# Mixture phase: the engine that issues the expert output tile stores to `slots_y`, and the waits that go with it

A Trainium2 kernel in raw Bass, reviewed for correctness before it was run.

## The reference

~~~python
import numpy as np
import jax
import jax.numpy as jnp
def _softmax(x, axis=-1):
    return jax.nn.softmax(x, axis=axis)
def _gelu(x):
    return jax.nn.gelu(x, approximate=True)
def _silu(x):
    return jax.nn.silu(x)
def _sigmoid(x):
    return jax.nn.sigmoid(x)
def _layernorm(x, axis=-1, eps=1e-05):
    m = jnp.mean(x, axis=axis, keepdims=True)
    v = jnp.var(x, axis=axis, keepdims=True)
    return (x - m) / jnp.sqrt(v + eps)
def _scatter_add(tgt, idx, src, axis=0):
    return tgt.at[idx].add(src)
def _segment_sum(src, seg, n):
    return jax.ops.segment_sum(src, seg, n)
kernel_name = 'mk_seq_postln_d1_jaxref_r4_d1227e'
def setup_inputs(seed: int=0):
    np.random.seed(seed)
    _w = jnp.asarray
    def _L0_attn_setup():
        import jax, jax.numpy as jnp
        import numpy as np
        import math
        N_HEAD = 16
        N_EMBD = 512
        HEAD_DIM = 128
        N_LAYER = 24
        EPS = 1e-05
        def _get_alibi_slopes(n_heads):
            def pow2(n):
                start = 2 ** (-2 ** (-(math.log2(n) - 3)))
                return [start * start ** i for i in range(n)]
            if math.log2(n_heads).is_integer():
                return pow2(n_heads)
            c = 2 ** math.floor(math.log2(n_heads))
            s = pow2(c)
            extra = _get_alibi_slopes(2 * c)
            return s + extra[0::2][:n_heads - c]
        ALIBI_SLOPES = jnp.asarray(np.array(_get_alibi_slopes(N_HEAD), dtype=np.float32))
        def rmsnorm(x, w, eps=EPS):
            xf = x.astype(jnp.float32)
            out = xf * jax.lax.rsqrt(jnp.mean(xf * xf, axis=-1, keepdims=True) + eps)
            return (out * w.astype(jnp.float32)).astype(x.dtype)
        key = jax.random.key(seed)
        ks = jax.random.split(key, 8)
        B, T, C, H, D = (2, 512, N_EMBD, N_HEAD, HEAD_DIM)
        sc = 1.0 / math.sqrt(C)
        proj_std = 0.5 / math.sqrt(C) / math.sqrt(N_LAYER)
        return {'x': jax.random.normal(ks[0], (B, T, C), jnp.float32), 'Wq': jax.random.normal(ks[1], (C, H * D), jnp.float32) * sc, 'Wk': jax.random.normal(ks[2], (C, H * D), jnp.float32) * sc, 'Wv': jax.random.normal(ks[3], (C, H * D), jnp.float32) * sc, 'Wproj': jax.random.normal(ks[4], (H * D, C), jnp.float32) * proj_std, 'q_rms_w': jnp.ones((D,), jnp.float32), 'k_rms_w': jnp.ones((D,), jnp.float32), 'subln_w': jnp.ones((D,), jnp.float32)}
    _L0_attn_in = _L0_attn_setup()
    def _L0_ffn_setup():
        import jax, jax.numpy as jnp
        import numpy as np
        NUM_EXPERTS = 8
        TOP_K = 2
        key = jax.random.key(seed)
        k1, k2, k3, k4 = jax.random.split(key, 4)
        B, T, C, E, D = (4, 512, 512, NUM_EXPERTS, 512)
        scale = 0.02
        return {'x': jax.random.normal(k1, (B, T, C), dtype=jnp.float32), 'w_router': jax.random.normal(k2, (C, E), dtype=jnp.float32) * scale, 'w_fc': jax.random.normal(k3, (E, C, D), dtype=jnp.float32) * scale, 'w_proj': jax.random.normal(k4, (E, D, C), dtype=jnp.float32) * scale}
    _L0_ffn_in = _L0_ffn_setup()
    _d = {'L0_attn_x': _L0_attn_in['x'], 'L0_attn_Wq': _L0_attn_in['Wq'], 'L0_attn_Wk': _L0_attn_in['Wk'], 'L0_attn_Wv': _L0_attn_in['Wv'], 'L0_attn_Wproj': _L0_attn_in['Wproj'], 'L0_attn_q_rms_w': _L0_attn_in['q_rms_w'], 'L0_attn_k_rms_w': _L0_attn_in['k_rms_w'], 'L0_attn_subln_w': _L0_attn_in['subln_w'], 'L0_ffn_w_router': _L0_ffn_in['w_router'], 'L0_ffn_w_fc': _L0_ffn_in['w_fc'], 'L0_ffn_w_proj': _L0_ffn_in['w_proj']}
    _x0 = _d['L0_attn_x']
    _d['L0_attn_x'] = jax.random.normal(jax.random.fold_in(jax.random.key(seed), 1), (4, 512, 512), dtype=_x0.dtype)
    del _x0
    return _d
def reference(L0_attn_x, L0_attn_Wq, L0_attn_Wk, L0_attn_Wv, L0_attn_Wproj, L0_attn_q_rms_w, L0_attn_k_rms_w, L0_attn_subln_w, L0_ffn_w_router, L0_ffn_w_fc, L0_ffn_w_proj):
    def _L0_attn_ref(x, Wq, Wk, Wv, Wproj, q_rms_w, k_rms_w, subln_w):
        import jax, jax.numpy as jnp
        import numpy as np
        import math
        N_HEAD = 16
        N_EMBD = 512
        HEAD_DIM = 128
        N_LAYER = 24
        EPS = 1e-05
        def _get_alibi_slopes(n_heads):
            def pow2(n):
                start = 2 ** (-2 ** (-(math.log2(n) - 3)))
                return [start * start ** i for i in range(n)]
            if math.log2(n_heads).is_integer():
                return pow2(n_heads)
            c = 2 ** math.floor(math.log2(n_heads))
            s = pow2(c)
            extra = _get_alibi_slopes(2 * c)
            return s + extra[0::2][:n_heads - c]
        ALIBI_SLOPES = jnp.asarray(np.array(_get_alibi_slopes(N_HEAD), dtype=np.float32))
        def rmsnorm(x, w, eps=EPS):
            xf = x.astype(jnp.float32)
            out = xf * jax.lax.rsqrt(jnp.mean(xf * xf, axis=-1, keepdims=True) + eps)
            return (out * w.astype(jnp.float32)).astype(x.dtype)
        B, T, C = x.shape
        H, D = (N_HEAD, HEAD_DIM)
        q = (x @ Wq).reshape(B, T, H, D)
        k = (x @ Wk).reshape(B, T, H, D)
        v = (x @ Wv).reshape(B, T, H, D)
        q = rmsnorm(q, q_rms_w)
        k = rmsnorm(k, k_rms_w)
        idx = jnp.arange(T)
        dist = jnp.maximum(idx[:, None] - idx[None, :], 0).astype(jnp.float32)
        bias = -dist[None, :, :] * ALIBI_SLOPES[:, None, None]
        causal = idx[:, None] >= idx[None, :]
        scale = 1.0 / math.sqrt(D)
        scores = jnp.einsum('bthd,bshd->bhts', q, k) * scale + bias[None]
        scores = jnp.where(causal[None, None], scores, -jnp.inf)
        attn = jax.nn.softmax(scores, axis=-1)
        y = jnp.einsum('bhts,bshd->bhtd', attn, v)
        y = rmsnorm(y, subln_w)
        y = y.transpose(0, 2, 1, 3).reshape(B, T, H * D)
        return y @ Wproj
    def _L0_ffn_ref(x, w_router, w_fc, w_proj):
        import jax, jax.numpy as jnp
        import numpy as np
        NUM_EXPERTS = 8
        TOP_K = 2
        B, T, C = x.shape
        E = w_fc.shape[0]
        x_flat = x.reshape(-1, C)
        N = x_flat.shape[0]
        router_logits = x_flat @ w_router
        top_vals, top_idx = jax.lax.top_k(router_logits, TOP_K)
        probs = jax.nn.softmax(top_vals, axis=-1)
        rows = jnp.arange(N)[:, None]
        w_tok = jnp.zeros((N, E), dtype=x.dtype).at[rows, top_idx].add(probs)
        h = jnp.einsum('nc,ecd->ned', x_flat, w_fc)
        h = jnp.square(jax.nn.relu(h))
        y = jnp.einsum('ned,edc->nec', h, w_proj)
        out = jnp.einsum('nec,ne->nc', y, w_tok)
        return out.reshape(B, T, C)
    x = L0_attn_x
    x = _layernorm(x + _L0_attn_ref(x, L0_attn_Wq, L0_attn_Wk, L0_attn_Wv, L0_attn_Wproj, L0_attn_q_rms_w, L0_attn_k_rms_w, L0_attn_subln_w), axis=-1)
    x = _layernorm(x + _L0_ffn_ref(x, L0_ffn_w_router, L0_ffn_w_fc, L0_ffn_w_proj), axis=-1)
    return x
_drawn_inputs = setup_inputs
def setup_inputs(seed=0):
    import zlib
    import numpy as np
    out = dict(_drawn_inputs(seed))
    spreads = {'L0_attn_q_rms_w': (1.0, 0.2),
     'L0_attn_k_rms_w': (1.0, 0.2),
     'L0_attn_subln_w': (1.0, 0.2)}
    factors = {}
    for name, (base, spread) in spreads.items():
        noise = np.random.default_rng([zlib.crc32(name.encode()), seed]).standard_normal(out[name].shape)
        drawn = base * np.exp(spread * noise) if base else spread * noise
        out[name] = jnp.asarray(drawn.astype(out[name].dtype))
    for name, factor in factors.items():
        out[name] = (out[name] * factor).astype(out[name].dtype)
    return out
~~~

## The kernel before

This version passed the check below.

Parts that the change does not touch are left out, as marked.

~~~python
from contextlib import ExitStack
import numpy as np
import concourse.bass as bass
from concourse import mybir
dt = mybir.dt
F32, F32R = dt.float32, dt.float32r
ALU = mybir.AluOpType
ACT = mybir.ActivationFunctionType
AX = mybir.AxisListType
P = 128
QB = 4
QP = P // QB
B, T, C = 4, 512, 512
H, D = 16, 128
EPS = 1e-5
NT = B * T // P
TB = T // P
CT = C // P
HG = 4
NHG = H // HG
GW = HG * D
MASKED = 1e30
GROUP_SLOPE = 2.0 ** (-HG / 2)
E = 8
F = 512
FT = F // P
SLOT_TILES = 2 * NT + E - 1
REGION_TILES = NT + 1
SPARE_TILE = E * REGION_TILES
X_CLEARED = 2
HEAD_STEP = 9
HEAD = 2
HEAD_LOADS = {HEAD_STEP: (0, 0), HEAD_STEP + 1: (0, 1), HEAD_STEP + 2: (1, 0), HEAD_STEP + 3: (1, 1)}
HEAD_SPLITS = {HEAD_STEP + 2: (0, 1), HEAD_STEP + 3: (2, 3), HEAD_STEP + 4: (4, 5), HEAD_STEP + 5: (6, 7)}
WHOLE = 2.0 ** 23
HALF_TILE = (P - 1) / (2.0 * P)
WB = 24
RAW = 8
W_ROUNDS = NHG * CT
YB = 4
# ... lines 41 to 50 left out
def load_blocks(sp, dst, y_scratch, tile, done):
    for b in range(QB):
        at = tile * (QB * (NHG + 1)) + b * (NHG + 1) + 1
        rows = y_scratch[at:at + NHG, :, :] if isinstance(tile, int) else y_scratch[bass.ds(at, NHG), :, :]
        sp.dma_start(dst[b * QP:(b + 1) * QP, :, :].rearrange("p g (a c) -> p (g a) c", a=QB),
                     rows.rearrange("g (a j) c -> j (g a) c", a=QB)).then_inc(done, 16)
def one(ap):
    return ap.rearrange("p o c -> p (o c)")
def rows_of(ap):
    return ap.rearrange("o p c -> (o p) c")
def attention_phase(nc, sem, x_t, w_all, qk_w, consts, y_scratch, ident, w_raw, w_hi, w_lo, early_loaded, subln_d, subln, yn,
                    w_last, out_first, seam, zeros_d, slots_x, slots_y, x_cleared, y_cleared, kept, early):
    ident_d, dist_d, slopes_d = consts
    x_raw, kn, q_store, ksq, qsq = kept
# ... lines 65 to 67 left out
    with ctx:
        def sb(name, shape, dtype=F32):
            return ctx.enter_context(nc.sbuf_tensor(name, shape, dtype))
# ... lines 71 to 94 left out
        def ps(name):
            return ctx.enter_context(nc.psum_tensor(name, [P, GW], F32))
# ... lines 97 to 128 left out
        FIRST = ((1, 0), (0, CT), (2, 0))
        last_it = its - 1
        LAST_STEP = its * TB - 1
# ... lines 132 to 135 left out
        def _(sp):
            for b in range(2):
                sp.nop(nofuse=True).then_inc(y_stored[b], 16)
            first = w_all[0:CT, :, :].rearrange("c p (m j) -> m p c j", m=3)
            sp.dma_start(x_raw[:, 0, :], x_t[0]).then_inc(x_loaded[0], 16)
# ... lines 141 to 160 left out
            def body(it, last):
                sp.wait_ge(w_ready, it * 3 + 3 * (CT - 1) + 1)
                sp.dma_start(w_raw[:, bass.ds(raw_block(it, 0), 3), :].rearrange("p m j -> p (m j)"),
                             rows_of(w_all[bass.ds(it + CT, 1), :, :])).then_inc(w_loaded, 16)
                for i in range(TB):
                    if last:
# ... lines 167 to 176 left out
                    if not last:
                        sp.wait_ge(x_ready, it * TB + i + 3)
                        sp.dma_start(x_raw[:, i % 2, :], rows_of(x_t[bass.ds((it * TB + i + 4) % NT, 1), :, :]))\
                            .then_inc(x_loaded[i % 2], 16)
                    sp.wait_ge(y_normed, it * TB + i + 1)
# ... lines 182 to 184 left out
                    sp.dma_start(x_slots[:, tiles, :], zeros_d.unsqueeze(1).to_broadcast([P, X_CLEARED, C]))\
                        .then_inc(x_cleared, 16)
                    sp.dma_start(y_slots[n] if last else rows_of(y_slots[bass.ds(n, 1), :, :]), zeros_d)\
                        .then_inc(y_cleared, 16)
            with sp.Fori(0, last_it) as it:
                body(it, False)
            left = SPARE_TILE + 1 - its * TB * X_CLEARED
            sp.dma_start(x_slots[:, its * TB * X_CLEARED:, :], zeros_d.unsqueeze(1).to_broadcast([P, left, C]))\
                .then_inc(x_cleared, 16)
            body(last_it, True)
            sp.wait_ge(y_stored[0], 16 * (((NHG - 1) * NT + 2) // 2 + 2))
            sp.wait_ge(y_turned, NHG)
# ... lines 197 to 200 left out
        def _(act):
# ... lines 202 to 324 left out
            with act.Fori(0, last_it) as it:
                body(it, False)
            body(last_it, True)
        @block.gpsimd
        def _(pool):
# ... lines 330 to 345 left out
            with pool.Fori(0, last_it) as it:
                body(it, False)
            body(last_it, True)
            rstd_y(its * TB + 1)
        @block.vector
        def _(dve):
# ... lines 352 to 369 left out
            def split_q(i, count):
                dve.wait_ge(q_rounded, count)
                if i == 0:
                    dve.nop(nofuse=True).then_inc(q_ready, 1)
                    return
                nc.vector.scalar_tensor_tensor(qt_lo[:, :, :].rearrange("p h t -> p (h t)"), qt_ps[:, :], q_scale[:, 0:1],
# ... lines 376 to 417 left out
            def set_biases():
# ... lines 419 to 421 left out
                dve.wait_ge(biases_set, HG)
                dve.nop(nofuse=True)
            def next_biases(hg):
                dve.wait_ge(logits_ready, (hg + 1) * B * TB * HG)
# ... lines 426 to 428 left out
                dve.wait_ge(biases_set, hg * HG + 2 * HG)
                dve.nop(nofuse=True)
            def turn_y(g, tile=0):
                if tile * NHG + g >= 2:
# ... lines 433 to 443 left out
            def body(hg, b, last):
                it = hg * B + b
                for i in range(TB):
# ... lines 447 to 450 left out
                    def logits(h):
                        dve.wait_ge(scored, n * HG + h + 1)
                        dve.nop(nofuse=True)
                        nc.vector.tensor_tensor_reduce(
                            out=logit[:, 0:width], in0=score_ps[:, 0:width],
# ... lines 456 to 510 left out
            with dve.Fori(0, B - 1) as b:
                body(NHG - 1, b, False)
            body(NHG - 1, B - 1, True)
            row_means(ysq, y_ms, y_squared, its * TB + 1, y_summed)
            dve.wait_ge(y_stored[0], 16 * (its * TB // 2 + 1))
            normalise_y(yn[:, 0, :], its * TB + 1)
        @block.tensor
        def _(pe):
# ... lines 519 to 529 left out
            def keep_busy(n):
                for _ in range(n):
                    nc.tensor.matmul(v_ps[:, 0:P], logit[:, 0:P], logit[:, 0:P], start=True, stop=True)
            def project_first(s, out, first=0, last=CT):
                for c in range(first, last):
# ... lines 535 to 564 left out
            def body(it, last):
                for i in range(TB):
# ... lines 567 to 572 left out
                    def score(h):
                        if i == 0:
                            nc.tensor.matmul(score_ps[:, 0:width], qt_first[:, h, :], kt_first[:, h, :],
                                             start=True, stop=True).then_inc(scored, 1)
                            return
                        for part in range(3):
# ... lines 579 to 643 left out
            with pe.Fori(0, last_it) as it:
                body(it, False)
            body(last_it, True)
    def wait_for_y(engine):
        engine.wait_ge(y_stored[0], 16 * (its * TB // 2 + 2))
# ... lines 649 to 658 left out
def before_step(s, limit):
    return isinstance(s, int) and s < limit
def mixture_phase(nc, sem, y_scratch, subln, out_first, seam, wait_for_y, x_d, w_experts,
                   x1_now, slot_now, x_cleared, zeros, slots_x, slots_g, slots_y, y_cleared, out_d, tables, shared,
                  x_nat, turned, route_tables, const_loaded, x_loaded):
    ident, w_raw, w_hi, w_lo, x1, slot, we_split, raw_loaded, dispatched, gates_sent = shared
# ... lines 665 to 667 left out
    with ctx:
        def sb(name, shape, dtype=F32):
            return ctx.enter_context(nc.sbuf_tensor(name, shape, dtype))
# ... lines 671 to 719 left out
        def ps(name):
            return ctx.enter_context(nc.psum_tensor(name, [P, C], F32))
# ... lines 722 to 743 left out
        LAST = NHG - 1
        def tile_of(tiles, t):
            return tiles[t] if isinstance(t, int) else rows_of(tiles[bass.ds(t, 1), :, :])
        def route_sync(sp):
            def load_y(t, b):
# ... lines 749 to 752 left out
            def step(s, b, h):
                if not before_step(s, 1) and not (isinstance(s, int) and s == NT - 2):
                    sp.wait_ge(y_turned, s * NHG + NHG)
                    if isinstance(s, int) and s == NT - 3:
                        wait_for_y(sp)
                    load_y(s + 2, b)
                if not before_step(s, 1):
                    sp.wait_ge(summed, s)
                    sp.nop(nofuse=True)
                    load_x(s + 1, 1 - b)
            sp.wait_ge(set_up, 5)
            sp.dma_start(slots_g.rearrange("(p k) o -> p (k o)", p=P), zeros[:, 0:SPARE_TILE + 1]).then_inc(g_cleared, 16)
            token_steps(sp, step)
        def route_scalar(act):
# ... lines 767 to 774 left out
            def keep_x1(t, b):
                act.wait_ge(x1_turned, t + 1)
                nc.scalar.activation(x1_t[:, :], x1_ps[:, :], ACT.Copy).then_inc(x1_t_ready, 1)
                out = x1[:, t, :] if isinstance(t, int) else one(x1[:, bass.ds(t, 1), :])
                nc.scalar.activation(out, x1_now[:, b, :], ACT.Copy).then_inc(x1_kept, 1)
            def second_weight(t, b):
                act.wait_ge(gap_ready, t + 1)
                act.wait_ge(gates_ready, t + 1)
                src = gap[:, t:t + 1] if isinstance(t, int) else gap[:, bass.ds(t, 1)]
                nc.scalar.activation(second[:, b:b + 1], src, ACT.Exp).then_inc(second_ready, 1)
            def step(s, b, h):
# ... lines 786 to 793 left out
        def route_gpsimd(pool):
            def load_head(m, raw):
# ... lines 796 to 798 left out
                e = pool.value_load(turn_i[0:1, 0:1], min_val=0, max_val=E - 1)
                src = rows_of(w_experts[bass.ds(e, 1), :, m * CT * F:(m + 1) * CT * F])\
                    .rearrange("p (c f) -> p c f", c=CT)
                at = expert_block(0) + m * CT
                dst = w_raw[:, m * CT:(m + 1) * CT, :] if raw else w_hi[:, at:at + CT, :]
                pool.dma_start(dst, src).then_inc(we_loaded[m], 16)
            def load_second_raw():
                pool.wait_ge(we_split, CT + FT)
                e = pool.value_load(turn_i[0:1, 1:2], min_val=0, max_val=E - 1)
                src = rows_of(w_experts[bass.ds(e, 1), :, :])
                pool.dma_start(w_raw[:, :, :].rearrange("p s f -> p (s f)"), src).then_inc(raw_loaded, 16)
            def split_head(c):
# ... lines 811 to 819 left out
            def dispatch(t, b):
                pool.wait_ge(slots_ready, t + 1)
                pool.nop(nofuse=True)
                for j in range(2):
                    pool.indirect_dma_start(slots_x, bass.IndirectOffsetOnAxis(ap=slot_now[:, b, j:j + 1], axis=0),
                                            x1_now[:, b, :], None).then_inc(dispatched[b], 16)
            def send_gates(t, b):
                pool.wait_ge(gates_ready, t + 3)
                pool.nop(nofuse=True)
                for j in range(2):
                    pool.indirect_dma_start(slots_g, bass.IndirectOffsetOnAxis(ap=slot_now[:, b, j:j + 1], axis=0),
                                            gate_now[:, b, j:j + 1], None).then_inc(gates_sent[b], 16)
            def step(s, b, h):
                if not before_step(s, 1):
                    inverse_std(s - 1)
                if not before_step(s, 2):
                    if isinstance(s, int) or b == 0:
                        pool.wait_ge(g_cleared, 16)
                        pool.wait_ge(x_cleared, 16 * (NHG * NT + 1))
                    dispatch(s - 2, b)
                    send_gates(s - 2, b)
                if isinstance(s, int) and s in HEAD_LOADS:
                    load_head(*HEAD_LOADS[s])
                if isinstance(s, int) and s in HEAD_SPLITS:
                    for c in HEAD_SPLITS[s][1::2]:
                        split_head(c)
                if isinstance(s, int) and s == NT - 2:
                    load_second_raw()
            pool.wait_ge(set_up, 2)
            token_steps(pool, step)
            return step, inverse_std, dispatch, send_gates
        def route_vector(dve):
# ... lines 852 to 858 left out
            def add_residual(t, b, loaded):
# ... lines 860 to 864 left out
                dve.wait_ge(stats_done, t + 1)
                dve.nop(nofuse=True)
                nc.vector.bn_aggr(mean_var[:, :], stats[:, :]).then_inc(var_ready, 1)
            def layernorm(t, b, sent):
                dve.wait_ge(rstd_ready, t + 1)
                if isinstance(t, int) and t == 0:
                    wait_for_y(dve)
                if sent is not None:
# ... lines 873 to 876 left out
            def choose(t):
                dve.wait_ge(routed, t + 1)
                nc.vector.tensor_copy(logits[:, :], router_ps[:, 0:E]).then_inc(logits_kept, 1)
                dve.wait_ge(logits_kept, t + 1)
                dve.nop(nofuse=True)
                nc.vector.max(best[:, :], logits[:, :]).then_inc(best_found, 1)
                dve.wait_ge(best_found, t + 1)
                dve.nop(nofuse=True)
                nc.vector.max_index(best_at[:, :], best[:, :], logits[:, :]).then_inc(best_placed, 1)
                out = gap[:, t:t + 1] if isinstance(t, int) else gap[:, bass.ds(t, 1)]
                nc.vector.tensor_tensor(out, best[:, 1:2], best[:, 0:1], ALU.subtract).then_inc(gap_ready, 1)
                dve.wait_ge(best_placed, t + 1)
# ... lines 889 to 903 left out
            def place(t, b, sent):
# ... lines 905 to 916 left out
                nc.vector.tensor_copy(slot_now[:, b, :], slot_f[:, :]).then_inc(slots_ready, 1)
                out = slot[:, t, :] if isinstance(t, int) else one(slot[:, bass.ds(t, 1), :])
                nc.vector.tensor_copy(out, slot_f[:, :])
                dve.wait_ge(run_ready, t + 2)
                out = run_at[:, t, :] if isinstance(t, int) else one(run_at[:, bass.ds(t, 1), :])
                nc.vector.tensor_copy(out, run[:, :]).then_inc(run_noted, 1)
            def choose_head():
# ... lines 924 to 959 left out
            def slot_tables(square_second, split_second):
# ... lines 961 to 987 left out
                then(nc.vector.tensor_copy(bases[:, :], floors[:, :].rearrange("p (e t) -> p e t", e=E)[:, :, 0]))
            dve.nop(nofuse=True).then_inc(gates_ready, 2)
            nc.vector.memset(half[:, :], -0.5).then_inc(set_up, 1)
            nc.vector.memset(eps[:, :], EPS).then_inc(set_up, 1)
# ... lines 992 to 995 left out
            def step(s, b, h):
                if isinstance(s, int) and s == 1:
                    dve.wait_ge(const_loaded, 96)
                    dve.nop(nofuse=True).then_inc(run_ready, 1)
                    nc.vector.tensor_copy(before_b[:, :], before[:, :]).then_inc(set_up, 1)
                src = w_raw[:, CT:2 * CT, :] if before_step(s, 1) else y_raw[:, 1 - b, :, :]
# ... lines 1002 to 1018 left out
                if not before_step(s, 2):
                    layernorm(s - 1, 1 - b, None if before_step(s, 3) else 32 * h - 32 + 32 * b)
                if isinstance(s, int) and s == HEAD_STEP:
                    choose_head()
                if isinstance(s, int) and s == HEAD_STEP + 1:
                    prepare_turns()
                turn_y(src, 1, s * NHG + NHG)
# ... lines 1026 to 1032 left out
                choose(s - 1)
                if isinstance(s, int) and s in HEAD_SPLITS:
                    for c in HEAD_SPLITS[s][0::2]:
                        split_head(c)
            token_steps(dve, step)
            return add_residual, place, gates, layernorm, choose, slot_tables, split_y
        def route_tensor(pe):
# ... lines 1040 to 1061 left out
            def rank(t):
                pe.wait_ge(both_ready, t + 1)
                nc.tensor.matmul(rank_ps, before_b[:, :], both[:, :], start=True, stop=True)
                nc.tensor.matmul(total_ps, ones_b[:, :], both[:, :], start=True, stop=True).then_inc(ranked, 1)
            def step(s, b, h):
                if before_step(s, 1):
# ... lines 1068 to 1083 left out
        WT = CT + FT
# ... lines 1085 to 1094 left out
        xs = (y_raw[:, 0, 0, :], y_raw[:, 0, 1, :], res[:, :], x1_t[:, :])
        hid, yo = y_raw[:, 0, 2:4, :], y_raw[:, 1, :, :]
        xt_hi, ht_hi = yt_hi[:, 0:2, :], yt_hi[:, 2:4, :]
        xt_lo, ht_lo = yt_lo[:, 0:2, :], yt_lo[:, 2:4, :]
# ... lines 1099 to 1102 left out
        RB, GB = 4, 8
        END_BATCHES = ((0, 4), (4, 8), (8, 12), (12, 14), (14, 16))
# ... lines 1105 to 1114 left out
        we_cast = sem("we_loaded")
        xs_loaded = [sem(f"xs_loaded{y}") for y in range(YB)]
        xs_turned, xt_rounded, xt_ready = sem("xs_turned"), sem("xt_rounded"), sem("xt_ready")
        up_done, relu_done, hid_ready = sem("up_done"), sem("relu_done"), sem("hid_ready")
        hid_turned, ht_rounded, ht_ready = sem("hid_turned"), sem("ht_rounded"), sem("ht_ready")
        down_done, yo_ready = sem("down_done"), sem("yo_ready")
        yo_stored = [sem(f"yo_stored{y}") for y in range(YB)]
        second_gathered = [sem(f"second_gathered{t}") for t in range(GB)]
        first_gathered, end_stats_done = [sem("first_gathered0"), sem("first_gathered1")], sem("e_stats_done")
        end_var_ready, end_var_biased, end_rstd_ready = sem("e_var_ready"), sem("e_var_biased"), sem("e_rstd_ready")
        mean_ready, fin_ready = sem("mean_ready"), sem("fin_ready")
        fin_stored = sem("fin_stored")
        g_slots = slots_g.rearrange("(k p) c -> k p c", p=P)
        y_slot = slots_y.rearrange("(k p) c -> k p c", p=P)
        out_tiles = out_d.rearrange("(t p) c -> t p c", p=P)
        LOOPED = (SLOT_TILES - 4) // YB
        def slot_steps(engine, slot_step, first=0):
            for k in range(first, YB if first else 0):
                slot_step(k, k % 2, k // 2, k % YB, k // YB)
            with engine.Fori(1 if first else 0, LOOPED) as quad:
                for y in range(YB):
                    slot_step(quad * YB + y, y % 2, quad * 2 + y // 2, y, quad)
            for k in range(YB * LOOPED, SLOT_TILES):
                slot_step(k, k % 2, k // 2, k % YB, k // YB)
        def more(k, ahead):
            return (k if isinstance(k, int) else YB * LOOPED - 1) + ahead < SLOT_TILES
        def slots_sync(sp):
            for y in range(YB):
                sp.nop(nofuse=True).then_inc(yo_stored[y], 16)
            def tile_at(k):
                return sp.value_load(from_tile[0:1, k:k + 1] if isinstance(k, int) else from_tile[0:1, bass.ds(k, 1)],
                                     min_val=0, max_val=SPARE_TILE)
            def load_rows(at, y):
                for u in range(QB):
                    sp.dma_start(xs[y][u * QP:(u + 1) * QP, :].rearrange("p (a c) -> p a c", a=QB),
                                 x_slots[bass.ds(at, 1), u, :, :, :].rearrange("o j a c -> (o j) a c"))\
                        .then_inc(xs_loaded[y], 16)
            def load_gates(at, y):
                sp.dma_start(gs[:, y:y + 1], rows_of(g_slots[bass.ds(at, 1), :, :])).then_inc(g_loaded[y], 16)
            sp.wait_ge(head_known, 2)
            head = sp.value_load(head_tile[0:1, 0:1], min_val=0, max_val=SPARE_TILE - REGION_TILES)
            for b in range(2):
                sp.wait_ge(dispatched[b], 32 * ((HEAD_STEP - b) // 2))
            sp.wait_ge(y_turned, NHG * (NT - 1))
            for k in range(HEAD):
                load_rows(head + k, k)
            for b in range(2):
                sp.wait_ge(gates_sent[b], 32 * ((HEAD_STEP - b) // 2))
            for k in range(HEAD):
                load_gates(head + k, k)
            sp.wait_ge(tables_known, 1)
            for b in range(2):
                sp.wait_ge(dispatched[b], 32 * (NT // 2))
            for k in range(HEAD, YB):
                load_rows(tile_at(k), k)
            for b in range(2):
                sp.wait_ge(gates_sent[b], 32 * (NT // 2))
            for k in range(HEAD, YB):
                load_gates(tile_at(k), k)
            for k in range(HEAD):
                sp.wait_ge(xs_turned, k + 1)
                load_rows(tile_at(k + YB), k)
            def slot_step(k, b, h, y, q):
                if more(k, 6):
                    ahead_at = tile_at(k + 6)
                    sp.wait_ge(xs_turned, k + 3)
                    sp.nop(nofuse=True)
                    load_rows(ahead_at, (y + 2) % YB)
                if more(k, 4):
                    at = tile_at(k + 4)
                sp.wait_ge(yo_ready, k + 1)
                sp.nop(nofuse=True)
                out = y_slot[k] if isinstance(k, int) else rows_of(y_slot[bass.ds(k, 1), :, :])
                sp.dma_start(out, yo[:, y, :]).then_inc(yo_stored[y], 16)
                if more(k, 4):
                    load_gates(at, y)
            sp.wait_ge(y_cleared, 16 * NHG * NT)
            slot_steps(sp, slot_step)
            for t in range(NT):
                sp.wait_ge(fin_ready, t + 1)
                sp.dma_start(out_tiles[t], x1[:, t, :]).then_inc(fin_stored, 16)
            sp.wait_ge(fin_stored, 16 * NT)
        def slots_gpsimd(pool, token_step, inverse_std, dispatch, send_gates):
            def load_turn(e, end, raw=True):
                at = turn_i[0:1, e:e + 1] if isinstance(e, int) else turn_i[0:1, bass.ds(e, 1)]
                src = rows_of(w_experts[bass.ds(pool.value_load(at, min_val=0, max_val=E - 1), 1), :, :])
                if raw:
                    pool.dma_start(w_raw[:, :, :].rearrange("p s f -> p (s f)"), src).then_inc(raw_loaded, 16)
                if end is not None:
                    pool.wait_ge(down_done, end)
                    pool.nop(nofuse=True)
                blk = expert_block(e)
                hi = w_hi[:, blk:blk + WT, :] if isinstance(e, int) else w_hi[:, bass.ds(blk, WT), :]
                pool.dma_start(hi.rearrange("p s f -> p (s f)"), src).then_inc(we_cast, 16)
            def split_turn(e):
                blk = expert_block(e)
                pool.wait_ge(raw_loaded, 16 * e)
                pool.wait_ge(we_cast, 16 * e)
                for s in range(WT):
                    hi, lo = (w[:, blk + s, :] if isinstance(e, int) else one(w[:, bass.ds(blk + s, 1), :])
                              for w in (w_hi, w_lo))
                    nc.gpsimd.tensor_tensor(lo, w_raw[:, s, :], hi, ALU.subtract).then_inc(we_split, 1)
                pool.wait_ge(we_split, WT * e + WT)
            token_step(NT - 1, 1, NT // 2 - 1)
            pool.wait_ge(routed, NT - 1)
            load_turn(1, None, False)
            inverse_std(NT - 1)
            dispatch(NT - 2, 0)
            send_gates(NT - 2, 0)
            dispatch(NT - 1, 1)
            send_gates(NT - 1, 1)
            pool.wait_ge(slots_known, 2)
            split_turn(1)
            pool.wait_ge(projected, NT)
            load_turn(2, None)
            split_turn(2)
            pool.wait_ge(tables_known, 2)
            with pool.Fori(3, E) as e:
                end = pool.value_load(end_i[0:1, bass.ds(e - 3, 1)], min_val=1, max_val=SLOT_TILES)
                load_turn(e, end)
                split_turn(e)
            def rows_stored(j, t):
                end = pool.value_load(due[0:1, j, t:t + 1], min_val=1, max_val=SLOT_TILES)
                for y in range(YB):
                    pool.wait_ge(yo_stored[y], (end + (YB - 1 - y)) // YB * 16 + 16)
                pool.nop(nofuse=True)
            def gather(t, j, done):
                pool.indirect_dma_start(x1[:, t, :], None, slots_y,
                                        bass.IndirectOffsetOnAxis(ap=slot_y[:, j, t:t + 1], axis=0),
                                        compute_op=ALU.add).then_inc(done, 16)
            def end_inverse_std(first, last):
                pool.wait_ge(end_var_biased, last)
                nc.gpsimd.tensor_tensor(end_rstd[:, first:last], end_var[:, first:last], end_half[:, 0:last - first],
                                        ALU.pow).then_inc(end_rstd_ready, last - first)
            pool.wait_ge(slots_known, 2)
            pool.wait_ge(x1_kept, NT)
            for t in range(NT):
                if t % 2 == 0:
                    rows_stored(0, t + 1)
                gather(t, 0, first_gathered[t // GB])
            for t in range(NT):
                if t % 2 == 0:
                    rows_stored(1, t + 1)
                if t % GB == 0:
                    pool.wait_ge(first_gathered[t // GB], 16 * GB)
                if t >= GB:
                    pool.wait_ge(second_gathered[t - GB], 16)
                gather(t, 1, second_gathered[t % GB])
            pool.wait_ge(end_set_up, 1)
            for first, last in END_BATCHES:
                end_inverse_std(first, last)
        def slots_scalar(act, second_weight, keep_x1):
            act.nop(nofuse=True).then_inc(hid_ready, 1)
            def round_x(b, count):
                act.wait_ge(xs_turned, count)
                nc.scalar.activation(xt_hi[:, b, :], xt[b], ACT.Copy).then_inc(xt_rounded, 1)
            def rectify(b, k):
                act.wait_ge(up_done, k + 1)
                act.wait_ge(hid_ready, k + 1)
                nc.scalar.activation(relu[:, :], h_ps[b][:, :], ACT.Relu).then_inc(relu_done, 1)
            def round_hid(b, k):
                act.wait_ge(hid_turned, k + 1)
                nc.scalar.activation(ht_hi[:, b, :], ht_ps[b][:, :], ACT.Copy).then_inc(ht_rounded, 1)
            def scale_out(k, b, y, q):
                act.wait_ge(down_done, k + 1)
                act.wait_ge(yo_stored[y], q * 16 + 16)
                act.wait_ge(g_loaded[y], q * 16 + 16)
                nc.scalar.activation(yo[:, y, :], ye_ps[b][:, :], ACT.Copy, scale=gs[:, y:y + 1]).then_inc(yo_ready, 1)
            second_weight(NT - 3, 1)
            act.wait_ge(last_projected, 1)
            round_x(0, 1)
            keep_x1(NT - 2, 0)
            act.wait_ge(last_projected, 2)
            round_x(1, 2)
            second_weight(NT - 2, 0)
            act.wait_ge(summed, NT - 1)
            rectify(0, 0)
            keep_x1(NT - 1, 1)
            round_hid(0, 0)
            second_weight(NT - 1, 1)
            rectify(1, 1)
            round_hid(1, 1)
            scale_out(0, 0, 0, 0)
            round_x(0, 3)
            scale_out(1, 1, 1, 0)
            rectify(0, 2)
            round_x(1, 4)
            def slot_step(k, b, h, y, q):
                round_hid(b, k)
                if more(k, 1):
                    rectify(1 - b, k + 1)
                if more(k, 2):
                    round_x(b, k + 3)
                scale_out(k, b, y, q)
            slot_steps(act, slot_step, HEAD)
            for t in range(NT):
                act.wait_ge(mean_ready, t + 1)
                nc.scalar.activation(x1[:, t, :], x1[:, t, :], ACT.Identity, scale=end_rstd[:, t:t + 1],
                                     bias=minus_mean[:, t:t + 1]).then_inc(fin_ready, 1)
        def slots_vector(dve, add_residual, place, gates, layernorm, choose, slot_tables, split_y):
            steps = [0]
            def then(op):
                steps[0] += 1
                op.then_inc(table_done, 1)
                dve.wait_ge(table_done, steps[0])
            nc.vector.memset(end_half[:, :], -0.5).then_inc(end_set_up, 1)
            def split_x(b, count):
                dve.wait_ge(xt_rounded, count)
                nc.vector.tensor_tensor(xt_lo[:, b, :], xt[b], xt_hi[:, b, :], ALU.subtract)\
                    .then_inc(xt_ready, 1)
            def turn_x(b, y, loaded, split=None):
                dve.wait_ge(xs_loaded[y], loaded)
                if split is not None:
                    dve.wait_ge(xt_ready, split)
                nc.vector.transpose(turned_columns(xt[b]), xs[y]).then_inc(xs_turned, 1)
            def square(b, count):
                dve.wait_ge(relu_done, count)
                nc.vector.tensor_tensor(hid[:, b, :], relu[:, :], relu[:, :], ALU.mult).then_inc(hid_ready, 1)
            def split_hid(b, k):
                dve.wait_ge(ht_rounded, k + 1)
                nc.vector.tensor_tensor(ht_lo[:, b, :], ht_ps[b][:, :], ht_hi[:, b, :], ALU.subtract)\
                    .then_inc(ht_ready, 1)
            all_slots = slot[:, :, :].rearrange("p t j -> p (t j)")
            def row_shifts():
                then(nc.vector.tensor_tensor(beyond[:, :, :], all_slots.unsqueeze(2).to_broadcast([P, 2 * NT, E - 1]),
                                             bases[:, 1:E].unsqueeze(1)
                                             .to_broadcast([P, 2 * NT, E - 1]), ALU.is_gt))
                then(nc.vector.tensor_tensor(ahead[:, :], end_tile[:, :], n_turn[:, :], ALU.subtract))
                then(nc.vector.tensor_tensor(moved[:, :], is_head[:, :], ahead[:, :], ALU.mult))
                then(nc.vector.tensor_reduce(first_ahead[:, :], moved[:, :], AX.X, ALU.add))
                then(nc.vector.tensor_tensor(ahead[:, :], ahead[:, :], moved[:, :], ALU.subtract))
                then(nc.vector.tensor_copy(ahead[:, 0:1], first_ahead[:, :]))
                then(nc.vector.tensor_tensor(shrink[:, :], ahead[:, 1:E], ahead[:, 0:E - 1], ALU.subtract))
                then(nc.vector.tensor_scalar(shrink[:, :], shrink[:, :], -float(REGION_TILES), float(P),
                                             ALU.add, ALU.mult))
                then(nc.vector.tensor_scalar(first_ahead[:, :], first_ahead[:, :], float(P), None, ALU.mult))
                then(nc.vector.tensor_tensor(beyond[:, :, :], beyond[:, :, :],
                                             shrink[:, :].unsqueeze(1).to_broadcast([P, 2 * NT, E - 1]), ALU.mult))
                then(nc.vector.tensor_reduce(shift[:, :], beyond[:, :, :], AX.X, ALU.add))
                then(nc.vector.scalar_tensor_tensor(place_y[:, :], all_slots, first_ahead[:, 0:1], shift[:, :],
                                                    ALU.add, ALU.add))
            def row_places():
# ... lines 1357 to 1369 left out
                for j in range(2):
                    then(nc.vector.tensor_scalar(due[:, j, :], due_f[:, :, j], WHOLE + (E - 2 + j) * REGION_TILES,
                                                 end_tile[:, E - 3 + j:E - 2 + j], ALU.subtract, ALU.add))
                dve.nop(nofuse=True).then_inc(slots_known, 1)
            add_residual(NT - 2, 0, 8 * NT)
            split_y(3, NT * NHG)
# ... lines 1376 to 1436 left out
        def slots_tensor(pe, project, turn_x1, route, rank, keep_busy):
# ... lines 1438 to 1444 left out
            def load_owner(k):
                at = owner[0:1, k:k + 1] if isinstance(k, int) else owner[0:1, bass.ds(k, 1)]
                return pe.value_load(at, min_val=0, max_val=E - 1)
            def up(b, e, count):
# ... lines 1449 to 1515 left out
def build(nc, a, out_d):
    y_scratch = nc.dram_tensor("y_scratch", [NT * QB * (NHG + 1), P, P], F32).ap()
    slots_x = nc.dram_tensor("slots_x", [(SPARE_TILE + 1) * P, C], F32).ap()
    slots_g = nc.dram_tensor("slots_g", [(SPARE_TILE + 1) * P, 1], F32).ap()
    slots_y = nc.dram_tensor("slots_y", [NHG * NT * P, C], F32).ap()
    ctx = ExitStack()
    with ctx:
        def sem(name):
            return ctx.enter_context(nc.semaphore(name))
        def sb(name, shape, dtype=F32):
            return ctx.enter_context(nc.sbuf_tensor(name, shape, dtype))
# ... lines 1527 to 1553 left out
        early_loaded = sem("early_loaded")
        x_cleared, y_cleared = sem("x_cleared"), sem("y_cleared")
        out_first = ctx.enter_context(nc.psum_tensor("out_first", [P, GW], F32))
        seam = (sem("y_turned"), sem("yt_rounded"), sem("yt_ready"), sem("projected"), sem("wp_loaded"),
                sem("wp_rounded"), sem("wp_ready"), [sem("y_loaded0"), sem("y_loaded1")])
        wait_for_y = attention_phase(nc, sem, a["x_t"], a["w_all"], a["qk_w"], (a["ident"], a["dist"], a["slopes"]),
                                     y_scratch, ident, w_raw, w_hi, w_lo, early_loaded, a["subln_w"], subln, x1_now,
                                     a["w_last"], out_first, seam, a["zeros"], slots_x, slots_y, x_cleared, y_cleared,
                                     (x_raw, kn, q_store, ksq, qsq), (load_first_x, load_route_consts))
        slot_now = sb("slot_now", [P, 2, 2], dt.uint32)
# ... lines 1564 to 1575 left out
        mixture_phase(nc, sem, y_scratch, subln, out_first, seam, wait_for_y, a["x"], a["w_experts"],
                      x1_now, slot_now, x_cleared, zeros, slots_x, slots_g, slots_y, y_cleared, out_d, tables, shared,
                      x_nat, (x_raw[:, 0, :], x_raw[:, 1, :]), (w_r, before, experts, run, floors, tiles, past),
                      const_loaded, x_loaded)
# ... lines 1580 to 1611 left out
def kernel(**inputs):
# ... lines 1613 to 1616 left out
    aps = {n: nc.dram_tensor(f"in_{n}", v.shape, F32, kind="ExternalInput").ap() for n, v in arrays.items()}
    out_d = nc.dram_tensor("out", [B * T, C], F32, kind="ExternalOutput").ap()
# ... lines 1619 to 1622 left out
~~~

## The change

The change moves the store of each finished expert output tile from the sync queue to the scalar engine's own queue. The scalar engine writes `yo`, waits for its own `yo_ready` count and issues the DMA into `slots_y` itself. In the slot loop the sync engine keeps only the row and gate prefetches, and waits for `yo_ready` only where it is about to overwrite a gate column. The wait for the zeroing of `slots_y` moves to the scalar engine with the stores.

~~~diff
--- before.py
+++ after.py
@@ -1181,15 +1181,12 @@
                     sp.nop(nofuse=True)
                     load_rows(ahead_at, (y + 2) % YB)
                 if more(k, 4):
                     at = tile_at(k + 4)
-                sp.wait_ge(yo_ready, k + 1)
-                sp.nop(nofuse=True)
-                out = y_slot[k] if isinstance(k, int) else rows_of(y_slot[bass.ds(k, 1), :, :])
-                sp.dma_start(out, yo[:, y, :]).then_inc(yo_stored[y], 16)
                 if more(k, 4):
+                    sp.wait_ge(yo_ready, k + 1)
+                    sp.nop(nofuse=True)
                     load_gates(at, y)
-            sp.wait_ge(y_cleared, 16 * NHG * NT)
             slot_steps(sp, slot_step)
             for t in range(NT):
                 sp.wait_ge(fin_ready, t + 1)
                 sp.dma_start(out_tiles[t], x1[:, t, :]).then_inc(fin_stored, 16)
@@ -1264,8 +1261,9 @@
             for first, last in END_BATCHES:
                 end_inverse_std(first, last)
         def slots_scalar(act, second_weight, keep_x1):
             act.nop(nofuse=True).then_inc(hid_ready, 1)
+            act.wait_ge(y_cleared, 16 * NHG * NT)
             def round_x(b, count):
                 act.wait_ge(xs_turned, count)
                 nc.scalar.activation(xt_hi[:, b, :], xt[b], ACT.Copy).then_inc(xt_rounded, 1)
             def rectify(b, k):
@@ -1279,8 +1277,12 @@
                 act.wait_ge(down_done, k + 1)
                 act.wait_ge(yo_stored[y], q * 16 + 16)
                 act.wait_ge(g_loaded[y], q * 16 + 16)
                 nc.scalar.activation(yo[:, y, :], ye_ps[b][:, :], ACT.Copy, scale=gs[:, y:y + 1]).then_inc(yo_ready, 1)
+                act.wait_ge(yo_ready, k + 1)
+                act.nop(nofuse=True)
+                out = y_slot[k] if isinstance(k, int) else rows_of(y_slot[bass.ds(k, 1), :, :])
+                act.dma_start(out, yo[:, y, :]).then_inc(yo_stored[y], 16)
             second_weight(NT - 3, 1)
             act.wait_ge(last_projected, 1)
             round_x(0, 1)
             keep_x1(NT - 2, 0)
~~~

## The check

The check is the build for the chip, then a run in the instruction-level simulator with its race detector on. The run must end, and the outputs must be finite and agree with the reference within bounds. The ways it can end:

A. it passes
B. a data race: two accesses to the same memory (SBUF, PSUM or DRAM) that nothing orders, a PSUM bank conflict among them
C. a semaphore race: a wait that different increments can meet, or an increment or clear that is not ordered with a wait and can change what the wait sees
D. deadlock or hang: instructions wait on each other for ever, whether the build finds the cycle, the simulator stops, or the run times out
E. NaN or inf turns up in an output or on the way
F. wrong values: finite, but they differ from the reference by more than the check allows
G. a read of memory that was never written or still holds another tile's data, or an access out of bounds
H. the build refuses the kernel: no space, an operand or instruction that the hardware rules do not allow, or a check of the builder such as low-precision accumulation
I. the chip stops the program with an error

## The review, before the run

**Write of `yo`, then the store.** The activation in `scale_out` increments `yo_ready`. `act.wait_ge(yo_ready, k + 1)` and the `nop` come before `act.dma_start(out, yo[:, y, :])`. Program order on one engine is not relied on, so the DMA reads finished data. `yo_ready` rises only on this engine, by one per k in order, so only tile k's activation can complete count k+1.

**Reuse of `yo`.** Tile k+4 overwrites buffer y after `act.wait_ge(yo_stored[y], q * 16 + 16)`. For q=0 the 16 comes from the sync `nop`. For q=1 the 32 needs the first store complete. At most one store per `yo_stored[y]` is in flight, so partial DMA increments cannot mix.

**`yo_stored` now has two sources.** The seed is from sync and the stores are from the scalar queue. Before the first store on y, the scalar engine has waited for 16, which only the seed can supply. Seed and store increments are therefore ordered, although they no longer come from one engine.

**Zeroing of `slots_y`.** Attention issues one clear per step, NHG*NT = 64, or 1024 counts. `act.wait_ge(y_cleared, 16 * NHG * NT)` asks for all 1024 before any store. The clears are issued by sync in attention and depend on nothing after this wait, so it cannot block for ever.

**Gather.** GPSIMD still waits on `yo_stored` through `rows_stored`. With `end` at least 1, the y=0 wait is at least 32. Even the smallest case therefore follows a scalar store, and through it the clears. Target rows and counts are unchanged. `x1` is covered separately by `x1_kept`.

**Gates.** `load_gates(at, y)` overwrites `gs[:, y]`, which `scale_out(k)` reads. The `yo_ready` wait and `nop` stay directly in front of it. The wait disappears only when `more(k, 4)` is false, for k = 35 to 38, and there sync loads nothing.

**Row loads.** `load_rows(ahead_at, (y + 2) % YB)` keeps `xs_turned >= k + 3`. It runs only for k up to 32, after the previous step's `yo_ready` wait, so sync gets no further ahead than before.

**Trips.** SLOT_TILES = 39 and LOOPED = 8. The scalar engine does k=0 and 1 by hand, 2 and 3 statically, 4 to 31 in `Fori(1, 8)`, and 32 to 38 statically. Each calls `scale_out` once, giving 39 stores. Inside the loop `more` evaluates 31+6 and 31+4, both below 39.

**Deadlock.** Scalar tile k+4 needs the gate load sync issues after `yo_ready >= k + 1`. Scalar has already produced that count, so no cycle forms. Sync no longer issues the `yo` stores, and nothing else waits for sync to do so. The final `fin_ready` waits keep sync behind the scalar engine's last pass.

**Build.** `y_slot` is in the enclosing scope. The dynamic destination is the expression sync used, at most tile 38 of 64. The Trainium skill's "DMA: Bandwidth & Descriptors" allows plain copies on the scalar queue as hardware DMAs. This copy has no cast and no transpose. Extra registers for the address in the four-way unrolled scalar loop are a small unknown.

**Numerics and initialisation.** The same values go to the same rows. Nothing new is read.

**Least trusted place.** The last four stores, k = 35 to 38, have no later wait on the scalar engine. GPSIMD waits only as far as `due` says. This was already so on sync, but there the later output stores shared the queue. Tiles beyond `due` are never gathered, so no result depends on them, and the tiles that are gathered are waited for by count.

Chances: A 91%, B 3%, C 2%, D 1%, E 0.3%, F 0.7%, G 0.5%, H 1%, I 0.5%.

Forecast: A

## The result

The version failed with a semaphore race.

~~~text
SemaphoreRace: The program ends on core 0 but no engine of the core is ordered after these semaphore increments. Wait for each on core 0 before the program ends (a plain Pool drain also waits for Pool's own DMAs):
  semaphore $234 yo_stored0: Activation (I-4239) (incremented it to 176)
  semaphore $235 yo_stored1: Activation (I-4251) (incremented it to 176)
  semaphore $236 yo_stored2: Activation (I-4260) (incremented it to 176)
~~~

## The repair

A later version passed the same check. Against the failing version:

~~~diff
--- before.py
+++ after.py
@@ -1184,18 +1184,20 @@
                     at = tile_at(k + 4)
                 if more(k, 4):
                     sp.wait_ge(yo_ready, k + 1)
                     sp.nop(nofuse=True)
                     load_gates(at, y)
             slot_steps(sp, slot_step)
             for t in range(NT):
                 sp.wait_ge(fin_ready, t + 1)
                 sp.dma_start(out_tiles[t], x1[:, t, :]).then_inc(fin_stored, 16)
+            for y in range(YB):
+                sp.wait_ge(yo_stored[y], 16 + 16 * ((SLOT_TILES - y + YB - 1) // YB))
             sp.wait_ge(fin_stored, 16 * NT)
         def slots_gpsimd(pool, token_step, inverse_std, dispatch, send_gates):
             def load_turn(e, end, raw=True):
                 at = turn_i[0:1, e:e + 1] if isinstance(e, int) else turn_i[0:1, bass.ds(e, 1)]
                 src = rows_of(w_experts[bass.ds(pool.value_load(at, min_val=0, max_val=E - 1), 1), :, :])
                 if raw:
                     pool.dma_start(w_raw[:, :, :].rearrange("p s f -> p (s f)"), src).then_inc(raw_loaded, 16)
                 if end is not None:
                     pool.wait_ge(down_done, end)
~~~

## Why

**What was lost.** Before the change, the sync engine issued the `yo` stores, then on the same queue the output stores `sp.dma_start(out_tiles[t], x1[:, t, :]).then_inc(fin_stored, 16)`, and last waited `sp.wait_ge(fin_stored, 16 * NT)`. That version passed, although no shown line waits for every `yo` store by count whatever `due` holds. The likely explanation is that the later stores on the same queue carried the order. The change issues the stores with `act.dma_start(out, yo[:, y, :]).then_inc(yo_stored[y], 16)`. The final `fin_stored` wait counts only the output stores, and the message shows that it gave the three last stores no order once they were on the scalar queue.

**The counts.** `SLOT_TILES` is 2*16 + 8 - 1 = 39, so k runs from 0 to 38.
- Buffers 0, 1 and 2 take ten stores each; their last are k = 36, 37 and 38.
- Buffer 3 takes nine; its last is k = 35.
- With the seed of 16, the final values are 176, 176, 176 and 160.

**The waits shown.** `act.wait_ge(yo_stored[y], q * 16 + 16)` waits for the previous use of a buffer. At k = 36 to 38, q is 9 and the wait is 160. At k = 35, q is 8 and the wait is 144. No later tile reuses any of the four buffers.

The only other shown wait is in `rows_stored`: `(end + (YB - 1 - y)) // YB * 16 + 16`, with `end` read at run time from `due`. At `end` = 39 it gives 176, 176, 176 and 160, which covers everything. At `end` = 36 it gives 160 for all four buffers.

That matches the message: semaphores 0, 1 and 2 are reported at 176, and `yo_stored3` is not. If these are all the waits, the largest `end` in this run was 36. Its wait reaches the last store of buffer 3 and misses the three after it.

The sync engine's `fin_ready` waits do not close the gap. They follow scalar activations that come after the issue of the stores. Issuing a DMA does not mean it has completed.

**The repair.** Before the final `fin_stored` wait, the sync engine waits on every `yo_stored[y]` for `16 + 16 * ((SLOT_TILES - y + YB - 1) // YB)`. The quotients are 42//4, 41//4, 40//4 and 39//4, that is 10, 10, 10 and 9. The thresholds are 176, 176, 176 and 160, exactly the final values.

The program can now end only when every store has landed, whatever `due` holds. This is a cure, because it adds the missing order. The wait for buffer 3 answers no line of this message; without the repair's waits, a largest `end` below 36 would leave that store uncovered too (not run). The diff holds nothing else. The waits stand after the output stores are issued, so they do not delay that issue.

**Not settled.** The value of `due` is not printed, and left-out lines could hold other waits on these semaphores. How the checker derived the order in the earlier version is inferred from its pass.

## On a chip

The output values should be unharmed: by the code, gathered rows are waited for through `due`, and the uncovered stores write only the scratch tensor `slots_y`. A store could still be writing and raising its semaphore as the program ends, since the Trainium skill's "DMA: Bandwidth & Descriptors" makes the full completion count the proof that data has landed. Nothing shown says whether such a late write or increment would disturb whatever runs next.

## The review in hindsight

The review found the place and even the lost order: "The last four stores, k = 35 to 38, have no later wait on the scalar engine" and "there the later output stores shared the queue." It then dismissed the matter with "Tiles beyond `due` are never gathered, so no result depends on them" and gave C 2%.

The unchecked assumption was that an increment matters only if a result depends on it. The run shows that the check also requires the increments of these DMA stores to be ordered before the program ends.

Two numbers from the shown code would have exposed the gap. Buffers 0 to 2 finish at 16 + 10 * 16 = 176, while the scalar engine's largest wait on them is 9 * 16 + 16 = 160. The GPSIMD wait depends on data and reaches 176 on all three only when `end` is 39. The closing `sp.wait_ge(fin_stored, 16 * NT)` covers a different queue once the stores have moved.

The other traces (reuse of `yo`, the gate waits, the clears and the 39 stores) agree with the result.

## What to carry to other kernels

When DMA stores move from one engine's queue to another, look for any order they drew from later DMAs on the old queue, above all the final wait of the program. For every semaphore that DMAs raise, compute the final value and find a wait for that value before the end, or an order that stands in for it (such as a plain Pool drain for Pool's own DMAs), even if the data is scratch that nobody reads. A wait whose threshold is computed at run time need not cover the last increments for every input. Reuse waits on a ring of buffers always leave the last use of each buffer uncovered.
